# A change to a kernel

A Trainium2 kernel in raw Bass. Each change is traced through the code before it is run; then its result is given, and at the end why.

## The inputs

From the reference program:

~~~python
kernel_name = 'mk_prb_d1_jaxref_r8_d067e6'
~~~

The reference program's inputs, by name, type and shape:

~~~text
L0_attn_x: float32 [2, 1024, 256]
L0_attn_Wq: float32 [256, 2048]
L0_attn_bq: float32 [2048]
L0_attn_Wk: float32 [256, 2048]
L0_attn_bk: float32 [2048]
L0_attn_Wv: float32 [256, 2048]
L0_attn_bv: float32 [2048]
L0_attn_Wo: float32 [2048, 256]
L0_attn_bo: float32 [256]
L0_ffn_gate_W_packed: int32 [2048, 128]
L0_ffn_gate_scales: float32 [2048, 8]
L0_ffn_up_W_packed: int32 [2048, 128]
L0_ffn_up_scales: float32 [2048, 8]
L0_ffn_down_W_packed: int32 [256, 1024]
L0_ffn_down_scales: float32 [256, 64]
~~~

## The kernel

This version passes the check below. Parts that the changes do not touch are left out, as marked.

~~~python
from contextlib import ExitStack
import numpy as np
import concourse.bass as bass
from concourse import mybir
F32, F32R = mybir.dt.float32, mybir.dt.float32r
BF16, I32, F8 = mybir.dt.bfloat16, mybir.dt.int32, mybir.dt.float8e4
ACT = mybir.ActivationFunctionType
ALU = mybir.AluOpType
AX = mybir.AxisListType
P = 128
BATCH, SEQ, DM = 2, 1024, 256
TOK = BATCH * SEQ
HEADS, DH = 16, 128
FF = 2048
QBLOCK = 32
KC = DM // P
NT = TOK // P
N = 512
EPS = 1e-5
SCALE = float(np.float32(1.0) / np.sqrt(np.float32(DH)))
GELU_A, GELU_B = 0.7978845608028654, 0.044715
LOADS = 4
MASKED = -3.0e38
def flat(ap):
    return ap.rearrange("p a b -> p (a b)")
def split_matmul(nc, out, w_hi, w_lo, m_hi, m_lo, start, stop):
    nc.tensor.matmul(out, w_hi, m_hi, start=start, stop=False)
    nc.tensor.matmul(out, w_hi, m_lo, start=False, stop=False)
    return nc.tensor.matmul(out, w_lo, m_hi, start=False, stop=stop)
def wait(eng, sem, count):
    if count > 0:
        eng.wait_ge(sem, count)
def norm_and_ffn(nc, sh, d):
    pass
def attention(nc, sh, d, out):
    NH = BATCH * HEADS
    GROUP = N // (SEQ // HEADS)
    GROUPS = NH // GROUP
    TILES = SEQ // P
    QT = N // P
    LAG = 3
    NJ = FF // P
    TC = TOK // N
    STEPS = NJ * TC
    W6 = 6 * P
    PAIR = 2 * DM
    ps, ident = sh["ps"], sh["ident"]
    xn_hi, xn_lo = sh["xn_hi"], sh["xn_lo"]
    rows_acc = sh["acc"][:].rearrange("p a (t k) -> p (a t) k", k=DM)
    flat_acc = flat(sh["acc"][:])
    S = [ps[:, 0:2, :], ps[:, 2:4, :]]
    O, M = ps[:, 4, :], ps[:, 7, :]
    T = [ps[:, 5, :], ps[:, 6, :]]
    D = [ps[:, 4, :], ps[:, 5, :]]
    WT = flat(ps[:, 6:8, :])[:, 0:W6]
    with ExitStack() as c:
        sb = lambda name, shape, dt: c.enter_context(nc.sbuf_tensor(name, shape, dt))
        sem = lambda name: c.enter_context(nc.semaphore(name))
        minus_one = sh["minus_one"]
        mask_row = sb("mask_row", [P, SEQ], BF16)
        bq, bk, bv, wq_in, kv_in, kv_hi, kv_lo = (
            sh[name] for name in ("bq", "bk", "bv", "wq_in", "kv_in", "kv_hi", "kv_lo"))
        bq_scaled = sb("bq_scaled", [P, HEADS], F32)
        vw_hi, vw_lo = sb("vw_hi", [P, KC, 2 * DH], F32R), sb("vw_lo", [P, KC, 2 * DH], F32R)
        wo_in = sb("wo_in", [P, DM], F32)
        wo_hi, wo_lo = sb("wo_hi", [P, 2, DM], F32R), sb("wo_lo", [P, 2, DM], F32R)
        wq_hi, wq_lo = sb("wq_hi", [P, LOADS, KC, DH], F32R), sb("wq_lo", [P, LOADS, KC, DH], F32R)
        q_all = sb("q_all", [P, GROUP, SEQ // HEADS, HEADS], F32)
        q_hi, q_lo = sb("q_hi", [P, 2, N], F32R), sb("q_lo", [P, 2, N], F32R)
        k_even = [sb(name, [P, N], F32R) for name in ("k_hi_even", "k_lo_even")]
        neg_max, row_sum, inv_sum = (sb(name, [P, 2 * TILES], F32) for name in ("neg_max", "row_sum", "inv_sum"))
        with ExitStack() as early:
            eb = lambda name, shape, dt: early.enter_context(nc.sbuf_tensor(name, shape, dt))
            w_hi, w_lo = eb("w_hi", [P, 4, W6], F32R), eb("w_lo", [P, 4, W6], F32R)
            act_buf = eb("act_buf", [P, 4, N], F32)
            hid_hi, hid_lo = eb("hid_hi", [P, 4, N], F32R), eb("hid_lo", [P, 4, N], F32R)
            raw = eb("raw", [P, 2, W6 // 2], I32)
            scales = eb("scales", [P, NJ, W6 // QBLOCK], F32)
            mag, sgn, codes = eb("mag", [P, W6], I32), eb("sgn", [P, W6], I32), eb("codes", [P, W6], I32)
            w_rows = eb("w_rows", [P, W6], F32)
            xn_rows = eb("xn_rows", [P, 2, 4, DM], F32)
            bo_col, bo_wide, bo_row = eb("bo_col", [P, KC], F32), eb("bo_wide", [P, KC, P], F32), eb("bo_row", [P, DM], F32)
            stats, mean_var = eb("stats", [P, NT, 6], F32), eb("mean_var", [P, NT, 2], F32)
            minus_half, var_eps, rstd, shift = (eb(name, [P, NT], F32) for name in ("minus_half", "var_eps", "rstd", "shift"))
        pt_hi, pt_lo = (sb(name, [P, 42, P], F32R) for name in ("pt_hi", "pt_lo"))
        o_hi, o_lo = sb("o_hi", [P, N], F32R), sb("o_lo", [P, N], F32R)
        k_odd = [sb(name, [P, N], F32R) for name in ("k_hi_odd", "k_lo_odd")]
        k_right = [sb(name, [P, N], F32R) for name in ("k_hi_right", "k_lo_right")]
        probs_all = sb("probs", [P, 26 * P], F32)
        v_hi, v_lo = (sb(name, [P, 2, TILES, DH], F32R) for name in ("v_hi", "v_lo"))
        x_in = [sem(f"x_in{q}") for q in range(5)]
        raw_in = [sem(f"raw_in{s}") for s in range(2)]
        first_scales_in, scales_in, bo_in, bq_in, kv_bias_in = (
            sem(s) for s in ("first_scales_in", "scales_in", "bo_in", "bq_in", "kv_bias_in"))
        first_scales_ready, scales_ready = sem("first_scales_ready"), sem("scales_ready")
        ident_zeroed, ident_made, ident_b_made, consts_set, bq_scaled_done = (
            sem(s) for s in ("ident_zeroed", "ident_made", "ident_b_made", "consts_set", "bq_scaled_done"))
        stats_done, mean_done, eps_done, rstd_done, shift_done = (
            sem(s) for s in ("stats_done", "mean_done", "eps_done", "rstd_done", "shift_done"))
        first_rows_done, rows_done = sem("first_rows_done"), sem("rows_done")
        bo_wide_done, bo_t_done, bo_row_done, bo_added = (
            sem(s) for s in ("bo_wide_done", "bo_t_done", "bo_row_done", "bo_added"))
        xt_done, xt_hi_done, xt_lo_done = sem("xt_done"), sem("xt_hi_done"), sem("xt_lo_done")
        ints_done, codes_done, w_rows_done = sem("ints_done"), sem("codes_done"), sem("w_rows_done")
        wt_done, wt_hi_done, wt_lo_done = sem("wt_done"), sem("wt_hi_done"), sem("wt_lo_done")
        gu_done, sq_done, inner_done, th_done, gated_done, hid_done = (
            sem(s) for s in ("gu_done", "sq_done", "inner_done", "th_done", "gated_done", "hid_done"))
        hid_hi_done, hid_lo_done, down_done, acc_done = (
            sem(s) for s in ("hid_hi_done", "hid_lo_done", "down_done", "acc_done"))
        kv_loaded, wq_loaded = sh["kv_loaded"], sh["wq_loaded"]
        kv_hi_done, kv_lo_done = sh["kv_hi_done"], sh["kv_lo_done"]
        wo_loaded, vw_loaded, vw_hi_done, vw_lo_done = (
            sem(s) for s in ("wo_loaded", "vw_loaded", "vw_hi_done", "vw_lo_done"))
        wq_hi_done, wq_lo_done, qp_done, q_even_done, q_odd_done = (
            sem(s) for s in ("wq_hi_done", "wq_lo_done", "qp_done", "q_even_done", "q_odd_done"))
        wo_hi_done, wo_lo_done = sem("wo_hi_done"), sem("wo_lo_done")
        mask_zeroed, mask_made = sem("mask_zeroed"), sem("mask_made")
        q_hi_done, q_lo_done = sem("q_hi_done"), sem("q_lo_done")
        scores_done, max_done, exp_done, inv_done, probs_done = (
            sem(s) for s in ("scores_done", "max_done", "exp_done", "inv_done", "probs_done"))
        pt_done, pt_hi_done, pt_lo_done = sem("pt_done"), sem("pt_hi_done"), sem("pt_lo_done")
        pv_done, o_hi_done, o_lo_done = sem("pv_done"), sem("o_hi_done"), sem("o_lo_done")
        job_done, job_hi_done, job_lo_done = sem("job_done"), sem("job_hi_done"), sem("job_lo_done")
        last_product_done, last_sum_done, out_stored = (sem(s) for s in ("last_product_done", "last_sum_done", "out_stored"))
        block = c.enter_context(nc.Block())
        FIRST, EARLY, LATE = range(3)
        EVEN = {0: {EARLY: "K0"}, 1: {FIRST: "K1"}, 2: {EARLY: "O0a"}, 3: {LATE: "O0b"}, 4: {EARLY: "V0", LATE: "V1"},
                6: {FIRST: "O1a"}, 7: {FIRST: "O1b"}}
        ODD = {0: {EARLY: "V2"}, 1: {FIRST: "K1"}, 2: {EARLY: "V3"}, 3: {LATE: "O0a"}, 4: {EARLY: "O0b", LATE: "K0"},
               6: {FIRST: "O1a"}, 7: {FIRST: "O1b"}}
        JOBS = {h: ODD if h % 2 else EVEN for h in range(NH)}
        JOBS[0] = {0: {EARLY: "V0"}, 1: {EARLY: "K1"}, 4: {EARLY: "V1"}, 5: {EARLY: "V2"}, 6: {EARLY: "K0"}, 7: {EARLY: "V3"}}
        JOBS[1] = {i: row for i, row in ODD.items() if i not in (0, 2)}
        JOBS[NH - 2] = {**EVEN, 5: {EARLY: "K1+"}, 6: {EARLY: "O1a"}, 7: {EARLY: "O1b"}}
        JOBS[NH - 1] = {0: {EARLY: "V2"}, 1: {FIRST: "V3"}, 2: {FIRST: "O0a", EARLY: "O0b"}, 4: {FIRST: "O1a"}, 5: {FIRST: "O1b"}}
        END = [("O", NH - 1, 1, 0), ("O", NH - 1, 1, 1), ("O", NH - 1, 0, 1), ("O", NH - 1, 0, 0)]
        PV_AT = {0: ((0, "left"),), 3: ((1, "left"),), 4: ((1, "right"),)}
        PV_AT_LAST = {0: ((0, "left"),), 2: ((1, "left"), (1, "right"))}
        Q_AFTER = {1: (0, 1), 2: (2, 3), 4: (4, 5), 5: (6, 7)}
        W_FIRST = {3: (0, 1), 5: (2, 3)}
        LAST_TILES = (4, 5, 6, 7, 1, 2, 3, 0)
        TAIL = {STEPS - 2: ("K", 0, 0)}
        X_AFTER_Q = {2: 1, 6: 2}
        W_AFTER_Q = {3: 0, 5: 1}
        ROWS_AT = {0: (4, 5), 1: (6, 7), 4: (8, 9), 5: (10, 11), 6: (12, 13), 7: (14, 15)}
        STATS_AT, SHIFT_AT = {2: 2, 4: 3}, {0: 1, 3: 2, 5: 3}
        INTS_AT = {0: (1, 0), 1: (1, 2), 5: (2, 0), 6: (2, 2)}
        CODES_AT, CODE_ROWS_AT, RSTDS_AT = {0: 0, 2: 1, 7: 2}, {1: 0, 4: 1}, {2: 2, 4: 3}
        W_AFTER_F = {4 * j - (4 if j == 2 else 6): j for j in range(2, NJ)}
        X_AFTER_F = {0: 3}
        BO_WIDE_AT, BO_ROW_AT = 9, 12
        ADD_BIAS_AT = {10 * g + 13 + part: (g, part) for g in range(TC) for part in range(4)}
        def job_of(h, i, where):
            name = JOBS[h].get(i, {}).get(where)
            if name is None:
                return None
            if name[0] == "K":
                return ("K", h if name == "K1" else h + 1, int(name[1]))
            if name[0] == "V":
                return ("V", h // 2, int(name[1]))
            return ("O", h - 1, int(name[1]), "ab".index(name[2]))
        ORDER = [TAIL[k] for k in sorted(TAIL)]
        ORDER += [job for h in range(NH) for i in range(TILES) for job in (job_of(h, i, w) for w in (FIRST, EARLY, LATE)) if job]
        ORDER += END
        nth = {job: k + 1 for k, job in enumerate(ORDER)}
        nth_hi = {job: k + 1 for k, job in enumerate(j for j in ORDER if j[0] != "O")}
        tile_of = lambda h, i: i if h + 1 < NH else LAST_TILES[i]
        tile_at = lambda s: tile_of(*divmod(s, TILES))
        step_of = lambda h, tile: h * TILES + (tile if h + 1 < NH else LAST_TILES.index(tile))
        banks_of = lambda i: 1 if i < QT else 2
        chunks_before = [0]
        for s in range(NH * TILES):
            chunks_before.append(chunks_before[-1] + banks_of(tile_at(s)))
        chunk_no = lambda s, ch: chunks_before[s] + ch
        probs = lambda s, i: probs_all[:, (0, 5, 11, 18)[i % 4] * P:((0, 5, 11, 18)[i % 4] + i + 1) * P]
        pt_stride = lambda i, ch: 4 if i >= QT and ch == 0 else 3
        pt_first = lambda i, ch: 29 + i if i < QT else 16 * ch + i - QT
        wq_space = [t[:].rearrange("p a b c -> p (a b c)") for t in (wq_hi, wq_lo)]
        def k_of(h, half):
            if half and h + 1 == NH:
                return [t[:, 0:N] for t in wq_space]
            return [t[:] for t in (k_right if half else (k_even, k_odd)[h % 2])]
        def q_of(h, half):
            if half and h + 1 == NH:
                return [t[:, N:2 * N] for t in wq_space]
            return [t[:, half, :] for t in (q_hi, q_lo)]
        q_count = lambda h, half: 2 * h + (half if h + 1 < NH else 1 - half) + 1
        def o_of(h, half):
            return [t[:] for t in (k_right if half == 0 and h + 1 == NH else (o_hi, o_lo))]
        o_parts = lambda h, half: (slice(2 * P, N), slice(0, 2 * P)) if half == 0 and h + 1 == NH else (slice(0, N),)
        def o_count(h, half, part=0):
            return 2 * h + half + 1 if h + 1 < NH else 2 * h + 1 if half else 2 * h + 2 + part
        new_group = lambda h: h % GROUP == GROUP - 1 and h + 1 < NH
        w_first = lambda h, i: [(h + 2) // GROUP * HEADS + n for n in W_FIRST.get(i, ())] if new_group(h + 1) else []
        q_steps = lambda h, i: Q_AFTER.get(i, ()) if new_group(h) else ()
        pv_at = lambda h, i: (PV_AT if h + 1 < NH else PV_AT_LAST).get(i, ()) if h else ()
        o_after = lambda h, i: [m for m, side in pv_at(h, i) if m == 0 or side == "right"]
        eager = lambda h, i: len(pv_at(h, i)) > 0 or (i in (0, 3, 4) and h + 1 < NH) or len(q_steps(h, i)) > 1
        TURNS = [("Q", 0, u) for u in range(8)] + [("F", k, 0) for k in range(STEPS)]
        for h in range(NH):
            for i in range(TILES):
                TURNS.append(("S", h, tile_of(h, i)))
                TURNS += [("Q", h // GROUP + 1, u) for u in q_steps(h, i)]
        place = {turn: k for k, turn in enumerate(TURNS)}
        bank_of = lambda *turn: S[place[turn] % 2]
        slot_of = lambda j: j % 4
        chunk_j = lambda k: k // (2 * TC) * 2 + k % 2
        half_no = lambda p, b: 2 * p + b + 1
        halves_at = lambda k: (((k - 3) // 2, 0) if k % 2 else ((k - 4) // 2, 1)) if k >= 3 else None
        v_view = lambda tile, j: tile[:, :, 2 * j:2 * j + 2, :]
        def pt_blocks(tile, i, ch):
            first, stride, blocks = pt_first(i, ch), pt_stride(i, ch), min(QT, i + 1 - ch * QT)
            return tile[:, first:first + stride * (blocks - 1) + 1:stride, :]
        def pt_keys(tile, m, b):
            i = max(QT * m, b)
            first = pt_first(i, b // QT) + pt_stride(i, b // QT) * (b % QT)
            return flat(tile[:, first:first + QT * (m + 1) - i, :])
        bank_a = bank_of("S", NH - 1, tile_of(NH - 1, TILES - 1))
        bank_b = bank_of("S", NH - 1, tile_of(NH - 1, TILES - 2))
        O_LAST = [bank_a[:, 1, :], bank_b[:, 1, :]]
        elsewhere = {("K", 0, 1): T[1], ("V", 0, 1): O, ("K", 1, 0): O, END[1]: bank_b[:, 0, :], END[3]: bank_a[:, 0, :]}
        LAST_BANKS = [bank_a[:, 0, :], T[0]]
        o_bank = lambda h, half, part: O_LAST[part] if half == 0 and h + 1 == NH else O
        bank_for = lambda job: elsewhere.get(job, M)
        as_v = lambda bank: bank.rearrange("p (t a k) -> p a t k", t=2, a=2)
        def freed_by(job):
            if job in (END[1], END[3], ("K", 0, 1), ("V", 0, 1)):
                return 0
            return max((nth[other] for other in ORDER[:nth[job] - 1] if (other in elsewhere) == (job in elsewhere)), default=0)
        xt_bank = lambda b: 4 + b % KC
        x_tiles = d["x"].rearrange("(t p) k -> p t k", p=P)
        kv_cols = lambda name, first, width: d[name].rearrange("(c p) n -> p c n", p=P)[:, :, first:first + width]
        def store_last(eng, t):
            tile = SEQ // P + t
            eng.wait_ge(last_sum_done, t + 1)
            eng.dma_start(out.rearrange("(t p) k -> p t k", p=P)[:, tile, :], rows_acc[:, tile, :]).then_inc(out_stored, 16)
        @block.sync
        def _(sp):
            def load_x(tiles, arrived):
                sp.dma_start(rows_acc[:, tiles, :], x_tiles[:, tiles, :]).then_inc(arrived, 16)
            def load_raw(j):
                wait(sp, ints_done, j - 1)
                slot = j % 2
                dst = raw[:, slot, :]
                rows, cols = slice(j * P, (j + 1) * P), slice(j * P // 2, (j + 1) * P // 2)
                sp.dma_start(dst[:, 0:P], d["gate"][rows, :]).then_inc(raw_in[slot], 16)
                sp.dma_start(dst[:, P:2 * P], d["up"][rows, :]).then_inc(raw_in[slot], 16)
                sp.dma_start(dst[:, 2 * P:3 * P].rearrange("p (c k) -> p c k", c=2),
                             d["down"].rearrange("(c p) k -> p c k", p=P)[:, :, cols]).then_inc(raw_in[slot], 16)
            def load_scales(first, last, arrived, parts):
                for part in parts:
                    if part < 2:
                        dst, src = scales[:, first:last, 8 * part:8 * part + 8], d[("gate_scales", "up_scales")[part]]
                        src = src.rearrange("(j p) b -> p j b", p=P)[:, first:last, :]
                    else:
                        h = part - 2
                        dst = scales[:, first:last, 16 + 4 * h:20 + 4 * h]
                        src = d["down_scales"][h * P:(h + 1) * P, :].rearrange("p (j b) -> p j b", b=4)[:, first:last, :]
                    sp.dma_start(dst, src).then_inc(arrived, 16)
            def load_q_block(n):
                wait(sp, wq_lo_done, n - LOADS + 1)
                sp.dma_start(wq_in[:, n % LOADS, :, :], kv_cols("wq", n % HEADS * DH, DH)
                             ).then_inc(wq_loaded[n % LOADS], 16)
            def load_vw(pair):
                sp.wait_ge(kv_lo_done, pair + 1)
                for h in (2 * pair, 2 * pair + 1):
                    sp.dma_start(kv_in[:, :, h % 2 * DH:(h % 2 + 1) * DH], kv_cols("wv", h % HEADS * DH, DH)
                                 ).then_inc(vw_loaded, 16)
            def load_wo(h):
                wait(sp, wo_lo_done, h)
                rows = slice(h % HEADS * DH, (h % HEADS + 1) * DH)
                sp.dma_start(wo_in[:], d["wo"][rows, :]).then_inc(wo_loaded, 16)
            def load_kw(pair):
                wait(sp, vw_lo_done, pair)
                sp.dma_start(kv_in[:], kv_cols("wk", pair * 2 * DH % (HEADS * DH), 2 * DH)).then_inc(kv_loaded, 16)
            def store(b):
                for half, ab in ((0, 0), (0, 1), (1, 0), (1, 1)) if b == 0 else [job[2:] for job in END[:3]]:
                    g = b * (SEQ // P // 2) + 2 * half + ab
                    sp.wait_ge(job_lo_done, nth[("O", b * HEADS + HEADS - 1, half, ab)])
                    sp.dma_start(out.rearrange("(t p) k -> p t k", p=P)[:, 2 * g:2 * g + 2, :],
                                 rows_acc[:, 2 * g:2 * g + 2, :]).then_inc(out_stored, 16)
# ... lines 282 to 309 left out
            for h in range(NH):
# ... lines 311 to 316 left out
                if h + 1 < NH:
                    load_wo(h + 1)
                if h % 2 and h + 1 < NH:
                    load_vw((h + 1) // 2)
                if h % 2 == 0 and h // 2 + 1 < NH // 2:
                    load_kw(h // 2 + 1)
            store(1)
# ... lines 324 to 326 left out
        def _(act):
            def wq_high(n):
                act.wait_ge(wq_loaded[n % LOADS], 16 * (n // LOADS + 1))
                wait(act, qp_done, n - LOADS + 1)
                nc.scalar.activation(flat(wq_hi[:, n % LOADS, :, :]), flat(wq_in[:, n % LOADS, :, :]), ACT.Copy
                                     ).then_inc(wq_hi_done, 1)
            def q_evacuate(o, u):
                n = 2 * u + 1
                if u == 0:
                    wait(act, q_lo_done, 2 * GROUP * o)
                act.wait_ge(qp_done, o * HEADS + n + 1)
                dst = q_all[:].rearrange("p m r c -> p (m r) c")[:, :, n:n + 1]
                nc.scalar.activation(dst.rearrange("p a b -> p (a b)"), bank_of("Q", o, u)[:, 1, :], ACT.Identity,
                                     bias=bq_scaled[:, n:n + 1], scale=SCALE).then_inc(q_odd_done, 1)
            def q_ahead(u):
                for n in (2 * u + 4, 2 * u + 5):
                    if n < HEADS:
                        wq_high(n)
            def row(t):
                g = t // 4
                act.wait_ge(shift_done, g + 1)
                wait(act, xt_done, KC * (g - 1))
                nc.scalar.activation(xn_rows[:, g % 2, t % 4, :], rows_acc[:, t, :], ACT.Identity, bias=shift[:, t:t + 1],
                                     scale=rstd[:, t:t + 1]).then_inc(rows_done, 1)
            def xn_high(g):
                for b in (2 * g, 2 * g + 1):
                    act.wait_ge(xt_done, b + 1)
                    nc.scalar.activation(xn_hi[:, b % KC, g * N:(g + 1) * N], ps[:, xt_bank(b), :], ACT.Copy
                                         ).then_inc(xt_hi_done, 1)
            def weights_high(j):
                act.wait_ge(wt_done, j + 1)
                wait(act, down_done, 4 * (j // 2 - 1) * 2)
                nc.scalar.activation(w_hi[:, slot_of(j), :], WT, ACT.Copy).then_inc(wt_hi_done, 1)
            def hid_high(k):
                act.wait_ge(hid_done, k + 1)
                wait(act, down_done, half_no((k - 4) // 2 if k % 2 == 0 else (k - 5) // 2, 1))
                nc.scalar.activation(hid_hi[:, k % 4, :], act_buf[:, k % 4, :], ACT.Copy).then_inc(hid_hi_done, 1)
            def wo_high(h):
                act.wait_ge(wo_loaded, 16 * (h + 1))
                nc.scalar.activation(wo_hi[:, h % 2, :], wo_in[:], ACT.Copy).then_inc(wo_hi_done, 1)
            def vw_high(pair):
                act.wait_ge(vw_loaded, 32 * (pair + 1))
                if pair:
                    act.wait_ge(job_done, nth[("V", pair - 1, 3)])
                nc.scalar.activation(flat(vw_hi[:]), flat(kv_in[:]), ACT.Copy).then_inc(vw_hi_done, 1)
            def kw_high(pair):
                if pair:
                    act.wait_ge(job_done, nth[("K", 2 * pair - 1, 1)])
                act.wait_ge(kv_loaded, 16 * (pair + 1))
                nc.scalar.activation(flat(kv_hi[:]), flat(kv_in[:]), ACT.Copy).then_inc(kv_hi_done, 1)
            def evacuate(job):
                if job is None or job[0] == "O":
                    return
                act.wait_ge(job_done, nth[job])
                if job[0] == "K":
                    _, h, half = job
                    ins = nc.scalar.activation(k_of(h, half)[0], bank_for(job), ACT.Identity,
                                               bias=bk[:, h % HEADS:h % HEADS + 1])
                else:
                    ins = nc.scalar.activation(v_view(v_hi, job[2]), as_v(bank_for(job)), ACT.Copy)
                ins.then_inc(job_hi_done, 1)
            def q_split(h, half):
                if h % GROUP == 0 and half == 0:
                    act.wait_ge(q_even_done, h + GROUP)
                    act.wait_ge(q_odd_done, h + GROUP)
                rows = q_all[:, h % GROUP, half * 32:half * 32 + 32, :].rearrange("p r c -> p (r c)")
                nc.scalar.activation(q_of(h, half)[0], rows, ACT.Copy).then_inc(q_hi_done, 1)
            def pt_high(s):
                i = tile_at(s)
                for ch in range(banks_of(i)):
                    at = chunk_no(s, ch)
                    blocks = min(QT, i + 1 - ch * QT)
                    act.wait_ge(pt_done, at + 1)
                    nc.scalar.activation(
                        pt_blocks(pt_hi, i, ch), T[at % 2][:, 0:blocks * P].rearrange("p (a b) -> p a b", b=P), ACT.Copy
                    ).then_inc(pt_hi_done, 1)
            def o_high(h, half):
                for part, cols in enumerate(o_parts(h, half)):
                    act.wait_ge(pv_done, o_count(h, half, part))
                    nc.scalar.activation(o_of(h, half)[0][:, cols], o_bank(h, half, part)[:, cols], ACT.Identity,
                                         bias=bv[:, h % HEADS:h % HEADS + 1]).then_inc(o_hi_done, 1)
            def exps(s):
                act.wait_ge(max_done, s + 1)
                row = probs(s, tile_at(s))
                nc.scalar.activation(row, row, ACT.Exp,
                                     bias=neg_max[:, s % 16:s % 16 + 1], scale=-1.0,
                                     accum_out=row_sum[:, s % 16:s % 16 + 1]).then_inc(exp_done, 1)
            act.dma_start(rows_acc[:, 2:4, :], x_tiles[:, 2:4, :]).then_inc(x_in[1], 16)
            act.dma_start(wq_in[:, 1, :, :], kv_cols("wq", DH, DH)).then_inc(wq_loaded[1], 16)
            act.dma_start(bq[:], d["bq"]).then_inc(bq_in, 16)
            act.dma_start(rows_acc[:, 8:12, :], x_tiles[:, 8:12, :]).then_inc(x_in[3], 16)
            wq_high(0)
            wq_high(1)
            act.wait_ge(bq_in, 16)
            nc.scalar.activation(bq_scaled[:], bq[:], ACT.Copy, scale=SCALE).then_inc(bq_scaled_done, 1)
            row(2)
            row(3)
            xn_high(0)
            wq_high(2)
            wq_high(3)
            act.wait_ge(bq_scaled_done, 1)
            for u in range(8):
                q_ahead(u)
                q_evacuate(0, u)
                if u == 0:
                    act.wait_ge(first_scales_in, 64)
                    nc.scalar.activation(flat(scales[:, 0:2, :]), flat(scales[:, 0:2, :]), ACT.Copy, scale=64.0
                                         ).then_inc(first_scales_ready, 1)
                if u in X_AFTER_Q:
                    xn_high(X_AFTER_Q[u])
                if u in W_AFTER_Q:
                    weights_high(W_AFTER_Q[u])
                for t in ROWS_AT.get(u, ()):
                    row(t)
                if u == 6:
                    act.wait_ge(scales_in, 64)
                    nc.scalar.activation(flat(scales[:, 2:NJ, :]), flat(scales[:, 2:NJ, :]), ACT.Copy, scale=64.0
                                         ).then_inc(scales_ready, 1)
            for k in range(STEPS):
                act.wait_ge(gu_done, k + 1)
                wait(act, hid_lo_done, k - 3)
                nc.scalar.activation(act_buf[:, k % 4, :], bank_of("F", k, 0)[:, 0, :], ACT.Square,
                                     scale=float(np.sqrt(GELU_B))).then_inc(sq_done, 1)
                if k > 0:
                    hid_high(k - 1)
                act.wait_ge(inner_done, k + 1)
                nc.scalar.activation(act_buf[:, k % 4, :], act_buf[:, k % 4, :], ACT.Tanh, scale=GELU_A
                                     ).then_inc(th_done, 1)
                if k - 1 in X_AFTER_F:
                    xn_high(X_AFTER_F[k - 1])
                if k - 1 in W_AFTER_F:
                    weights_high(W_AFTER_F[k - 1])
                if k == BO_ROW_AT:
                    act.wait_ge(bo_t_done, 1)
                    nc.scalar.activation(bo_row[:], M[:, 0:DM], ACT.Copy).then_inc(bo_row_done, 1)
                if k == STEPS - 8:
                    kw_high(0)
                if k == STEPS - 6:
                    vw_high(0)
                evacuate(TAIL.get(k))
                if k == STEPS - 2:
                    act.wait_ge(wt_done, NJ)
                    q_split(0, 0)
            hid_high(STEPS - 1)
            for s in range(NH * TILES):
                h, i = divmod(s, TILES)
                if s:
                    evacuate(job_of(*divmod(s - 1, TILES), LATE))
                if s >= LAG:
                    pt_high(s - LAG)
                evacuate(job_of(h, i, FIRST))
                if i > 0 and not eager(h, i - 1) or i == 0 and h > 0:
                    exps(s - 1)
                if eager(h, i):
                    exps(s)
                evacuate(job_of(h, i, EARLY))
                if i == 0 and h + 1 < NH:
                    wait(act, scores_done, s)
                    q_split(h, 1)
                for n in w_first(h, i):
                    wq_high(n)
                if i == 2:
                    wo_high(h)
                    if h % 2 and h + 1 < NH:
                        kw_high((h + 1) // 2)
                    if h % 2 == 0 and h:
                        vw_high(h // 2)
                if i == 5 and not new_group(h) and h + 1 < NH:
                    act.wait_ge(scores_done, s)
                    q_split(h + 1, 0)
                if i == 6 and new_group(h):
                    q_split(h + 1, 0)
                if i == 3 and h + 2 == NH:
                    q_split(h + 1, 1)
                for m in o_after(h, i):
                    o_high(h - 1, m)
                for u in q_steps(h, i):
                    q_evacuate(h // GROUP + 1, u)
                    for n in (2 * u + 4, 2 * u + 5):
                        if n < HEADS:
                            wq_high((h + 1) // GROUP * HEADS + n)
            exps(NH * TILES - 1)
            pt_high(NH * TILES - 3)
            pt_high(NH * TILES - 2)
            pt_high(NH * TILES - 1)
            o_high(NH - 1, 1)
            o_high(NH - 1, 0)
            store_last(act, 1)
        @block.gpsimd
        def _(pool):
            def low(dst, src, high, high_done, count, done):
                pool.wait_ge(high_done, count)
                nc.gpsimd.tensor_tensor(dst, src, high.bitcast(F32), ALU.subtract).then_inc(done, 1)
            def vw_low(pair):
                low(flat(vw_lo[:]), flat(kv_in[:]), flat(vw_hi[:]), vw_hi_done, pair + 1, vw_lo_done)
            def kw_low(pair):
                low(flat(kv_lo[:]), flat(kv_in[:]), flat(kv_hi[:]), kv_hi_done, pair + 1, kv_lo_done)
            def wq_low(n):
                slot = n % LOADS
                low(flat(wq_lo[:, slot, :, :]), flat(wq_in[:, slot, :, :]), flat(wq_hi[:, slot, :, :]), wq_hi_done, n + 1,
                    wq_lo_done)
            def q_low(h, half):
                rows = q_all[:, h % GROUP, half * 32:half * 32 + 32, :].rearrange("p r c -> p (r c)")
                low(q_of(h, half)[1], rows, q_of(h, half)[0], q_hi_done, q_count(h, half), q_lo_done)
            def rstds(g):
                pool.wait_ge(eps_done, g + 1)
                tiles = slice(4 * g, 4 * g + 4)
                nc.gpsimd.tensor_tensor(rstd[:, tiles], var_eps[:, tiles], minus_half[:, tiles], ALU.pow
                                        ).then_inc(rstd_done, 1)
            def make_codes(j):
                pool.wait_ge(ints_done, j + 1)
                wait(pool, w_rows_done, j)
                nc.gpsimd.tensor_tensor(codes[:], mag[:], sgn[:], ALU.add).then_inc(codes_done, 1)
            def make_rows(j):
                pool.wait_ge(codes_done, j + 1)
                wait(pool, wt_done, j)
                if j == 0:
                    pool.wait_ge(first_scales_ready, 1)
                if j == 2:
                    pool.wait_ge(scales_ready, 1)
                values = codes[:].bitcast(F8).rearrange("p (b k four) -> p b k four", k=QBLOCK, four=4)[:, :, :, 0]
                scale = scales[:, j:j + 1, :].rearrange("p a b -> p b a").to_broadcast([P, W6 // QBLOCK, QBLOCK])
                nc.gpsimd.tensor_tensor(w_rows[:].rearrange("p (b k) -> p b k", k=QBLOCK), values, scale, ALU.mult
                                        ).then_inc(w_rows_done, 1)
            def add_bias(g, part):
                pool.wait_ge(bo_row_done, 1)
                pool.wait_ge(acc_done, half_no(g * (TC + 1) + TC, 1))
                row = rows_acc[:, 4 * g + part, :]
                nc.gpsimd.tensor_tensor(row, row, bo_row[:], ALU.add).then_inc(bo_added, 1)
            nc.gpsimd.memset(sh["ident_b"][:], 0.0).then_inc(sh["masks_zeroed"], 1)
            pool.wait_ge(sh["masks_zeroed"], 1)
            nc.gpsimd.affine_select(out=sh["ident_b"][:], in_=sh["ident_b"][:], compare_op=ALU.not_equal, fill=1.0, base=0,
                                    pattern=[[-1, P]], channel_multiplier=1).then_inc(ident_b_made, 1)
            nc.gpsimd.memset(ident[:], 0.0).then_inc(ident_zeroed, 1)
            nc.gpsimd.memset(minus_half[:], -0.5).then_inc(consts_set, 1)
            nc.gpsimd.memset(minus_one[:], -1.0).then_inc(consts_set, 1)
            pool.wait_ge(ident_zeroed, 1)
            nc.gpsimd.affine_select(out=ident[:], in_=ident[:], compare_op=ALU.not_equal, fill=1.0, base=0,
                                    pattern=[[-1, P]], channel_multiplier=1).then_inc(ident_made, 1)
            nc.gpsimd.memset(mask_row[:], 0.0).then_inc(mask_zeroed, 1)
            pool.wait_ge(mask_zeroed, 1)
            nc.gpsimd.affine_select(out=mask_row[:, SEQ - P:SEQ], in_=mask_row[:, SEQ - P:SEQ], compare_op=ALU.is_ge,
                                    fill=MASKED, base=0, pattern=[[-1, P]], channel_multiplier=1
                                    ).then_inc(mask_made, 1)
            wq_low(0)
            pool.wait_ge(consts_set, 2)
            rstds(0)
            wq_low(1)
            rstds(1)
            wq_low(2)
            wq_low(3)
            for u in range(8):
                for n in (2 * u + 4, 2 * u + 5):
                    if n < HEADS:
                        wq_low(n)
                if u in CODES_AT:
                    make_codes(CODES_AT[u])
                if u in CODE_ROWS_AT:
                    make_rows(CODE_ROWS_AT[u])
                if u in RSTDS_AT:
                    rstds(RSTDS_AT[u])
            for k in range(STEPS):
                j = 2 + k // 4
                if k % 4 == 0 and 2 < j < NJ:
                    make_codes(j)
                if k % 4 == 1 and j < NJ:
                    make_rows(j)
                if k == STEPS - 2:
                    pool.wait_ge(wt_done, NJ)
                    q_low(0, 0)
                pool.wait_ge(hid_hi_done, k + 1)
                wait(pool, down_done, half_no((k - 4) // 2 if k % 2 == 0 else (k - 5) // 2, 1))
                nc.gpsimd.tensor_tensor(hid_lo[:, k % 4, :], act_buf[:, k % 4, :], hid_hi[:, k % 4, :].bitcast(F32), ALU.subtract
                                        ).then_inc(hid_lo_done, 1)
                if k in ADD_BIAS_AT:
                    add_bias(*ADD_BIAS_AT[k])
                if k == STEPS - 8:
                    kw_low(0)
                if k == STEPS - 5:
                    vw_low(0)
            for s in range(NH * TILES):
                h, i = divmod(s, TILES)
                at = slice(s % 16, s % 16 + 1)
                if i == 6 and new_group(h):
                    q_low(h + 1, 0)
                pool.wait_ge(exp_done, s + 1)
                nc.gpsimd.tensor_tensor(inv_sum[:, at], row_sum[:, at], minus_one[:], ALU.pow).then_inc(inv_done, 1)
                pool.wait_ge(inv_done, s + 1)
                row = probs(s, tile_of(h, i))
                nc.gpsimd.tensor_tensor(row, row, inv_sum[:, at].to_broadcast([P, (tile_of(h, i) + 1) * P]),
                                        ALU.mult).then_inc(probs_done, 1)
                if i == 0 and h + 1 < NH:
                    q_low(h, 1)
                if i == 2:
                    low(wo_lo[:, h % 2, :], wo_in[:], wo_hi[:, h % 2, :], wo_hi_done, h + 1, wo_lo_done)
                    if h % 2 and h + 1 < NH:
                        kw_low((h + 1) // 2)
                    if h % 2 == 0 and h:
                        vw_low(h // 2)
                for n in w_first(h, i):
                    wq_low(n)
                if i == 3 and h + 2 == NH:
                    q_low(h + 1, 1)
                if i == 4 and not new_group(h) and h + 1 < NH:
                    q_low(h + 1, 0)
        @block.vector
        def _(dve):
            def statistics(first, last):
                for t in range(first, last):
                    if t in (0, 2) or t >= 4 and t % 4 == 0:
                        dve.wait_ge(x_in[t // 2 if t < 4 else t // 4 + 1], 16)
                    nc.vector.bn_stats(stats[:, t, :], rows_acc[:, t, :]).then_inc(stats_done, 1)
            def variances(g):
                for t in range(4 * g, 4 * g + 4):
                    dve.wait_ge(stats_done, t + 1)
                    nc.vector.bn_aggr(mean_var[:, t, :], stats[:, t, :]).then_inc(mean_done, 1)
                dve.wait_ge(mean_done, 4 * g + 4)
                nc.vector.tensor_scalar(var_eps[:, 4 * g:4 * g + 4], mean_var[:, 4 * g:4 * g + 4, 1], EPS, None,
                                        ALU.add).then_inc(eps_done, 1)
            def shifts(g):
                dve.wait_ge(rstd_done, g + 1)
                tiles = slice(4 * g, 4 * g + 4)
                nc.vector.scalar_tensor_tensor(shift[:, tiles], mean_var[:, tiles, 0], -1.0, rstd[:, tiles], ALU.mult, ALU.mult
                                               ).then_inc(shift_done, 1)
            def first_rows():
                for t in range(2):
                    nc.vector.scalar_tensor_tensor(
                        xn_rows[:, 0, t, :], rows_acc[:, t, :], mean_var[:, t, 0:1], rstd[:, t:t + 1].to_broadcast([P, DM]),
                        ALU.subtract, ALU.mult).then_inc(first_rows_done, 1)
            def xn_low(g):
                for b in (2 * g, 2 * g + 1):
                    ch = b % KC
                    dve.wait_ge(xt_hi_done, b + 1)
                    nc.vector.tensor_tensor(xn_lo[:, ch, g * N:(g + 1) * N], ps[:, xt_bank(b), :],
                                            xn_hi[:, ch, g * N:(g + 1) * N].bitcast(F32), ALU.subtract
                                            ).then_inc(xt_lo_done, 1)
            def integer(j, part):
                slot = j % 2
                if part == 0:
                    dve.wait_ge(raw_in[slot], j // 2 * 48 + 48)
                    wait(dve, codes_done, j)
                dst = mag if part < 2 else sgn
                pairs = dst[:].rearrange("p (k two) -> p k two", two=2)
                first, op0, second, op1 = (
                    (7, ALU.bitwise_and, 2, ALU.logical_shift_left), (2, ALU.logical_shift_right, 28, ALU.bitwise_and),
                    (8, ALU.bitwise_and, 4, ALU.logical_shift_left), (128, ALU.bitwise_and, None, None))[part]
                if second is None:
                    ins = nc.vector.tensor_scalar(pairs[:, :, part % 2], raw[:, slot, :], first, None, op0)
                else:
                    ins = nc.vector.tensor_scalar(pairs[:, :, part % 2], raw[:, slot, :], first, second, op0, op1)
                if part == 3:
                    ins.then_inc(ints_done, 1)
            def weights_low(j):
                dve.wait_ge(wt_hi_done, j + 1)
                nc.vector.tensor_tensor(w_lo[:, slot_of(j), :], WT, w_hi[:, slot_of(j), :].bitcast(F32), ALU.subtract
                                        ).then_inc(wt_lo_done, 1)
            def add_down(p, b):
                tc = p % TC
                if p == tc * (TC + 1) + 2 * TC:
                    dve.wait_ge(bo_added, 4 * tc + 4)
                dve.wait_ge(down_done, half_no(p, b))
                sums = flat_acc[:, (2 * tc + b) * PAIR:(2 * tc + b + 1) * PAIR]
                nc.vector.tensor_tensor(sums, D[b], sums, ALU.add).then_inc(acc_done, 1)
            def evacuate(job):
                if job is None:
                    return
                if job[0] == "K":
                    _, h, half = job
                    dve.wait_ge(job_hi_done, nth_hi[job])
                    k_hi, k_lo = k_of(h, half)
                    ins = nc.vector.scalar_tensor_tensor(k_lo, bank_for(job), bk[:, h % HEADS:h % HEADS + 1],
                                                         k_hi.bitcast(F32), ALU.add, ALU.subtract)
                elif job[0] == "V":
                    dve.wait_ge(job_hi_done, nth_hi[job])
                    ins = nc.vector.tensor_tensor(v_view(v_lo, job[2]), as_v(bank_for(job)),
                                                  v_view(v_hi, job[2]).bitcast(F32), ALU.subtract)
                else:
                    _, h, half, ab = job
                    dve.wait_ge(job_done, nth[job])
                    g = h // HEADS * (SEQ // P // 2) + 2 * half + ab
                    sums = flat_acc[:, g * PAIR:(g + 1) * PAIR]
                    ins = nc.vector.tensor_tensor(sums, bank_for(job), sums, ALU.add)
                ins.then_inc(job_lo_done, 1)
            def wq_low(n):
                dve.wait_ge(wq_hi_done, n + 1)
                slot = n % LOADS
                nc.vector.tensor_tensor(
                    flat(wq_lo[:, slot, :, :]), flat(wq_in[:, slot, :, :]), flat(wq_hi[:, slot, :, :]).bitcast(F32),
                    ALU.subtract).then_inc(wq_lo_done, 1)
            def q_evacuate(o, u):
                n = 2 * u
                dve.wait_ge(qp_done, o * HEADS + n + 1)
                dst = q_all[:].rearrange("p m r c -> p (m r) c")[:, :, n:n + 1]
                nc.vector.tensor_scalar(dst.rearrange("p a b -> p (a b)"), bank_of("Q", o, u)[:, 0, :], bq[:, n:n + 1],
                                        SCALE, ALU.add, ALU.mult).then_inc(q_even_done, 1)
            def q_step(o, u):
                if u == 0:
                    dve.wait_ge(q_lo_done, 2 * GROUP * o)
                    dve.wait_ge(wq_lo_done, o * HEADS + LOADS)
                q_evacuate(o, u)
                for n in (2 * u + 4, 2 * u + 5):
                    if n < HEADS:
                        wq_low(o * HEADS + n)
            def pt_low(s, ch):
                i = tile_at(s)
                at = chunk_no(s, ch)
                blocks = min(QT, i + 1 - ch * QT)
                dve.wait_ge(pt_hi_done, at + 1)
                nc.vector.tensor_tensor(
                    pt_blocks(pt_lo, i, ch), T[at % 2][:, 0:blocks * P].rearrange("p (a b) -> p a b", b=P),
                    pt_blocks(pt_hi, i, ch).bitcast(F32), ALU.subtract).then_inc(pt_lo_done, 1)
            def o_low(h, half):
                for part, cols in enumerate(o_parts(h, half)):
                    dve.wait_ge(o_hi_done, o_count(h, half, part))
                    hi, lo = (t[:, cols] for t in o_of(h, half))
                    nc.vector.scalar_tensor_tensor(lo, o_bank(h, half, part)[:, cols], bv[:, h % HEADS:h % HEADS + 1],
                                                   hi.bitcast(F32), ALU.add, ALU.subtract).then_inc(o_lo_done, 1)
# ... lines 744 to 769 left out
            for k in range(STEPS):
# ... lines 771 to 774 left out
                nc.vector.scalar_tensor_tensor(at, at, 1.0, gate, ALU.add, ALU.mult).then_inc(inner_done, 1)
                if k and k < STEPS - 1 and halves_at(k - 1):
                    add_down(*halves_at(k - 1))
                dve.wait_ge(th_done, k + 1)
# ... lines 779 to 798 left out
            for s in range(NH * TILES):
                h, i = divmod(s, TILES)
                if s:
                    evacuate(job_of(*divmod(s - 1, TILES), LATE))
                if s >= LAG:
                    for ch in range(banks_of(tile_at(s - LAG))):
                        pt_low(s - LAG, ch)
                evacuate(job_of(h, i, FIRST))
                dve.wait_ge(scores_done, s + 1)
                tile, width = tile_of(h, i), (tile_of(h, i) + 1) * P
                nc.vector.tensor_tensor_reduce(
                    probs(s, tile), flat(bank_of("S", h, tile))[:, 0:width], mask_row[:, SEQ - width:SEQ],
                    -1.0, -MASKED, ALU.add, ALU.min, neg_max[:, s % 16:s % 16 + 1]).then_inc(max_done, 1)
                evacuate(job_of(h, i, EARLY))
                if s == 1:
                    add_down(*halves_at(STEPS + 1))
# ... lines 815 to 819 left out
            def pt_lows(s):
                for ch in range(banks_of(tile_at(s))):
                    pt_low(s, ch)
# ... lines 823 to 830 left out
            for t in range(2):
                dve.wait_ge(last_product_done, t + 1)
                row = rows_acc[:, SEQ // P + t, :]
                nc.vector.tensor_tensor(row, LAST_BANKS[t][:, 0:DM], row, ALU.add).then_inc(last_sum_done, 1)
        @block.tensor
        def _(pe):
            def bank_free(*turn):
                if place[turn] < 2:
                    return
                kind, a, b = TURNS[place[turn] - 2]
                if kind == "S":
                    pe.wait_ge(max_done, step_of(a, b) + 1)
                elif kind == "F":
                    pe.wait_ge(hid_done, a + 1)
                else:
                    pe.wait_ge(q_even_done, a * GROUP + b + 1)
                    pe.wait_ge(q_odd_done, a * GROUP + b + 1)
            def idle(products):
                for _ in range(products):
                    nc.tensor.matmul(M[:, 0:P], sh["ident_b"][:], sh["ident_b"][:], start=True, stop=True)
            def transpose_xn(g):
                wait(pe, xt_lo_done, KC * g)
                for t in range(4):
                    if g == 0 and t < 2:
                        pe.wait_ge(first_rows_done, t + 1)
                    else:
# ... lines 857 to 863 left out
            def transpose_weights(j):
                pe.wait_ge(w_rows_done, j + 1)
                wait(pe, wt_lo_done, j)
                for b in range(6):
                    last = nc.tensor.transpose(WT[:, b * P:(b + 1) * P], w_rows[:, b * P:(b + 1) * P], ident[:])
                last.then_inc(wt_done, 1)
# ... lines 870 to 897 left out
            def project_k(h, half):
                pe.wait_ge(kv_lo_done, h // 2 + 1)
                first = h // HEADS * SEQ + half * N
                part, cols = slice(h % 2 * DH, (h % 2 + 1) * DH), slice(first, first + N)
                for ch in range(KC):
                    last = split_matmul(nc, bank_for(("K", h, half)), kv_hi[:, ch, part], kv_lo[:, ch, part], xn_hi[:, ch, cols],
                                        xn_lo[:, ch, cols], ch == 0, ch == KC - 1)
                return last
            def project_v(pair, j):
                pe.wait_ge(vw_lo_done, pair + 1)
                for t in range(2):
                    first = pair * 2 // HEADS * SEQ + (2 * j + t) * P
                    part = slice(first, first + P)
                    for ch in range(KC):
                        last = split_matmul(nc, bank_for(("V", pair, j))[:, t * 2 * DH:(t + 1) * 2 * DH], xn_hi[:, ch, part],
                                            xn_lo[:, ch, part], vw_hi[:, ch, :], vw_lo[:, ch, :], ch == 0, ch == KC - 1)
                return last
# ... lines 915 to 928 left out
            def run(job):
                if job is None:
                    return
                wait(pe, job_lo_done, freed_by(job))
                last = {"K": project_k, "V": project_v, "O": output}[job[0]](*job[1:])
                if job != END[3]:
                    last.then_inc(job_done, 1)
# ... lines 936 to 946 left out
            def first_q_step():
                for v in range(2):
                    pe.wait_ge(wq_lo_done, v + 1)
                    for ch in range(KC):
                        pe.wait_ge(xt_hi_done, ch + 1)
                        for w in (wq_hi, wq_lo):
                            nc.tensor.matmul(bank_of("Q", 0, 0)[:, v, :], w[:, v, ch, :], xn_hi[:, ch, 0:N],
                                             start=ch == 0 and w is wq_hi, stop=False)
                for v in range(2):
                    for ch in range(KC):
# ... lines 957 to 963 left out
                bank_free("S", h, tile)
# ... lines 965 to 975 left out
                    last = split_matmul(nc, bank_of("S", h, tile)[:, bank, 0:width], hi[:, cols], lo[:, cols],
                                        keys_hi[:, 0:width], keys_lo[:, 0:width], True, True)
# ... lines 978 to 1006 left out
            def last_left():
                h = NH - 1
                for bank, newest, tiles, blocks in ((O_LAST[0], 3, (2, 3), (0, 1, 2, 3)), (O_LAST[1], 0, (0, 1), (0, 1))):
                    pe.wait_ge(pt_lo_done, chunk_no(step_of(h, newest), 0) + 1)
                    for b in blocks:
                        first = max(b, tiles[0])
                        keys = slice(pt_first(first, 0) + 3 * b, pt_first(first, 0) + 3 * b + tiles[1] + 1 - first)
                        last = split_matmul(nc, bank[:, first * P:(tiles[1] + 1) * P], v_hi[:, h % 2, b, :], v_lo[:, h % 2, b, :],
                                            flat(pt_hi[:, keys, :]), flat(pt_lo[:, keys, :]), b == blocks[0], b == blocks[-1])
                    last.then_inc(pv_done, 1)
# ... lines 1017 to 1048 left out
            for s in range(NH * TILES):
                h, i = divmod(s, TILES)
                if s >= LAG:
                    transposes(s - LAG)
                run(job_of(h, i, FIRST))
                scores(s)
                run(job_of(h, i, EARLY))
                if s == 1:
                    down(*halves_at(STEPS + 1))
                    down(*halves_at(STEPS + 2))
                for m, side in pv_at(h, i):
                    with_v(h - 1, m, side)
                run(job_of(h, i, LATE))
                for u in q_steps(h, i):
                    q_step(h // GROUP + 1, u)
# ... lines 1064 to 1072 left out
def layer(nc, d, out):
    with ExitStack() as c:
        sb = lambda name, shape, dt: c.enter_context(nc.sbuf_tensor(name, shape, dt))
        sh = {
            "xn_hi": sb("xn_hi", [P, KC, TOK], F32R), "xn_lo": sb("xn_lo", [P, KC, TOK], F32R),
            "acc": sb("acc", [P, KC, TOK], F32), "ident": sb("ident", [P, P], F32),
            "ps": c.enter_context(nc.psum_tensor("ps", [P, 8, N], F32)),
        }
        sem = lambda name: c.enter_context(nc.semaphore(name))
# ... lines 1082 to 1091 left out
def kernel(**inputs):
# ... lines 1093 to 1104 left out
    for short, (name, shape) in names.items():
        a = np.ascontiguousarray(inputs[name])
        if shape is not None:
            a = a.reshape(shape)
        elif a.ndim == 1:
            a = np.ascontiguousarray(a.reshape(-1, P).T)
        arrays[f"in_{short}"] = a
        d[short] = nc.dram_tensor(f"in_{short}", a.shape, mybir.dt.from_np(a.dtype), kind="ExternalInput").ap()
    out = nc.dram_tensor("out", (TOK, DM), F32, kind="ExternalOutput").ap()
# ... lines 1114 to 1117 left out
~~~

## The check

Each version is built for the chip and then run in the instruction-level simulator with its race detector on. The run must end, and the outputs must be finite and agree with the reference within bounds. A version can fail by a data race, a semaphore race, a deadlock, NaN or inf, wrong values, a read of memory that it has not written, or a refusal by the build. The simulator fills memory that was never written with NaN and refuses most reads of bytes that still belong to an earlier tile.

## Change 1, to the kernel above

~~~diff
--- before.py
+++ after.py
@@ -124,19 +124,20 @@
         last_product_done, last_sum_done, out_stored = (sem(s) for s in ("last_product_done", "last_sum_done", "out_stored"))
         block = c.enter_context(nc.Block())
         FIRST, EARLY, LATE = range(3)
-        EVEN = {0: {EARLY: "K0"}, 1: {FIRST: "K1"}, 2: {EARLY: "O0a"}, 3: {LATE: "O0b"}, 4: {EARLY: "V0", LATE: "V1"},
+        EVEN = {0: {EARLY: "K0"}, 1: {FIRST: "K1"}, 2: {EARLY: "V0"}, 3: {LATE: "O0a"}, 4: {EARLY: "O0b", LATE: "V1"},
                 6: {FIRST: "O1a"}, 7: {FIRST: "O1b"}}
         ODD = {0: {EARLY: "V2"}, 1: {FIRST: "K1"}, 2: {EARLY: "V3"}, 3: {LATE: "O0a"}, 4: {EARLY: "O0b", LATE: "K0"},
                6: {FIRST: "O1a"}, 7: {FIRST: "O1b"}}
         JOBS = {h: ODD if h % 2 else EVEN for h in range(NH)}
-        JOBS[0] = {0: {EARLY: "V0"}, 1: {EARLY: "K1"}, 4: {EARLY: "V1"}, 5: {EARLY: "V2"}, 6: {EARLY: "K0"}, 7: {EARLY: "V3"}}
-        JOBS[1] = {i: row for i, row in ODD.items() if i not in (0, 2)}
+        JOBS[0] = {0: {EARLY: "V0"}, 1: {EARLY: "K1"}, 4: {EARLY: "V1"}, 6: {EARLY: "K0"}, 7: {EARLY: "V2"}}
+        JOBS[1] = {i: row for i, row in ODD.items() if i}
         JOBS[NH - 2] = {**EVEN, 5: {EARLY: "K1+"}, 6: {EARLY: "O1a"}, 7: {EARLY: "O1b"}}
         JOBS[NH - 1] = {0: {EARLY: "V2"}, 1: {FIRST: "V3"}, 2: {FIRST: "O0a", EARLY: "O0b"}, 4: {FIRST: "O1a"}, 5: {FIRST: "O1b"}}
         END = [("O", NH - 1, 1, 0), ("O", NH - 1, 1, 1), ("O", NH - 1, 0, 1), ("O", NH - 1, 0, 0)]
         PV_AT = {0: ((0, "left"),), 3: ((1, "left"),), 4: ((1, "right"),)}
         PV_AT_LAST = {0: ((0, "left"),), 2: ((1, "left"), (1, "right"))}
         Q_AFTER = {1: (0, 1), 2: (2, 3), 4: (4, 5), 5: (6, 7)}
+        VW_AT = 5
         W_FIRST = {3: (0, 1), 5: (2, 3)}
         LAST_TILES = (4, 5, 6, 7, 1, 2, 3, 0)
         TAIL = {STEPS - 2: ("K", 0, 0)}
@@ -489,8 +490,8 @@
                     wo_high(h)
                     if h % 2 and h + 1 < NH:
                         kw_high((h + 1) // 2)
-                    if h % 2 == 0 and h:
-                        vw_high(h // 2)
+                if i == VW_AT and h % 2 and h + 1 < NH:
+                    vw_high((h + 1) // 2)
                 if i == 5 and not new_group(h) and h + 1 < NH:
                     act.wait_ge(scores_done, s)
                     q_split(h + 1, 0)
@@ -621,8 +622,8 @@
                     low(wo_lo[:, h % 2, :], wo_in[:], wo_hi[:, h % 2, :], wo_hi_done, h + 1, wo_lo_done)
                     if h % 2 and h + 1 < NH:
                         kw_low((h + 1) // 2)
-                    if h % 2 == 0 and h:
-                        vw_low(h // 2)
+                if i == VW_AT and h % 2 and h + 1 < NH:
+                    vw_low((h + 1) // 2)
                 for n in w_first(h, i):
                     wq_low(n)
                 if i == 3 and h + 2 == NH:
~~~

### Trace

1. The diff, in order.
- `EVEN`: "V0" moves from (4, EARLY) to (2, EARLY). "O0a" moves from (2, EARLY) to (3, LATE), and "O0b" from (3, LATE) to (4, EARLY). This touches `v_hi`/`v_lo`, bank M (`ps[:, 7, :]`), `o_hi`/`o_lo`, `job_done`, `job_hi_done` and `job_lo_done`.
- `JOBS[0]`: "V2" moves from 5 to 7, and "V3" leaves head 0.
- `JOBS[1]`: row 2 of `ODD` is kept, so "V3" of pair 0 runs at (1, 2).
- `VW_AT = 5` is a new constant.
- ACT: `vw_high` moves from even h at i=2 to odd h at i=5, with the pair becoming (h+1)//2. It touches `vw_hi`, `kv_in` and `vw_hi_done`.
- Pool: `vw_low` moves in the same way and touches `vw_lo` and `vw_lo_done`.

2. Job numbering. `ORDER`, `nth` and `nth_hi` are computed from `JOBS`, so the counts move with the tables. ACT and DVE each call `evacuate` for FIRST, EARLY and (one step later) LATE, in the same order as `run` on PE. `JOBS[NH - 2]` takes the new `EVEN` and overrides 5, 6 and 7; 5 was empty, so no job is lost. Even h=2 now lists K0, K1, V0, O0a, O0b, V1, O1a, O1b, the same eight jobs. Pair 0 gets V0, V1 and V2 in head 0 and V3 in head 1, so all four are present. The numbering is sound.

3. `vw_hi` reuse. Does the earlier `vw_high(1)` at (1, 5) overwrite weights that a V job of pair 0 still needs? It holds `act.wait_ge(job_done, nth[("V", pair - 1, 3)])`. V3 of pair 0 now runs at (1, 2), before step 5 on PE, so the wait is met without PE needing pair 1. PE increments `job_done` on V3's last matmul, and matmuls complete in order. `vw_low` on Pool follows `vw_hi_done`, so `vw_lo` is ordered too. This closes on that `wait_ge`.

4. `kv_in` sharing. At h=1, `load_vw(1)` waits `kv_lo_done` >= 2, which `kw_low(1)` gives at (1, 2). `vw_high(1)` at i=5 waits `vw_loaded` >= 64, reached after two more 16-increments. At h=2, `load_kw(2)` waits `vw_lo_done` >= 2, now reached at (1, 5). The overwriting load remains behind the last reader. The last trip is odd h=29, with pair 15; `h + 1 < NH` excludes h=31. Pairs 0 to 15 are each made once, pair 0 by the unchanged `vw_high(0)`.

5. Could `vw_high` at i=5 block on SP? `load_wo(h + 1)` needs `wo_lo_done` >= h+1, done by Pool at i=2, and `load_vw` needs `kv_lo_done` from i=2. Both precede i=5. SP lines between `for h` and `load_wo` are left out. At h=7 they may hold Q-block loads; `load_q_block` of block n needs block n-4's low part, and for local block 15 that is block 11, made at u=3, i=2. No cycle shows.

6. The O jobs. "O0a" at (3, LATE) and "O0b" at (4, EARLY) read `o_hi`/`o_lo` of half 0. The next writers are `o_high(h - 1, 1)` and `o_low`, triggered by `pv_done` of half 1's right part, which PE issues after `run(job_of(h, i, EARLY))` at i=4. The read therefore precedes the increment on PE. `ODD` uses the same positions, but what closes it is the `pv_done` wait in `o_high`.

7. V3 of pair 0 at (1, 2). Its readers are head 0's right half at (1, 4), and later head 1. `evacuate` runs on ACT and DVE in step 2. Whether `with_v` waits for it is in lines left out. Nothing printed shows that read failing.

8. `v_hi` reuse by the moved V0. The tile is `[P, 2, TILES, DH]`, and `v_view(tile, j)` is `tile[:, :, 2 * j:2 * j + 2, :]`: both heads, key tiles 2j and 2j+1. There is no pair index, so V(1, 0) overwrites key tiles 0 and 1 of heads 0 and 1. Who reads those last? Head 1's values are used during h=2, by `with_v(h - 1, m, side)` from `PV_AT = {0: ((0, "left"),), 3: ((1, "left"),), 4: ((1, "right"),)}`.

9. Which key tiles does (1, "left") take? The body of `with_v` is left out. Query half 1 is tiles 4 to 7, and causal attention needs key blocks 0 to 7, so blocks 0 and 1 must enter through left or right. In the passing version V0 ran at (4, EARLY), ahead of the right part at (4), with no printed read guard in `evacuate`. `last_left` uses blocks 0 to 3 for a left side, and `pt_keys` splits blocks by `b // QT`. So left holds blocks 0 to 3, read on PE at i=3.

10. The new order on PE for h=2, s=18 and 19. At s=18, `run` issues V(1, 0) into M and increments `job_done`. At s=19 come `transposes(16)`, `scores(19)`, then `with_v(1, 1, "left")`, reading `v_hi[:, 1, 0:4, :]`. Meanwhile ACT at s=18 does `pt_high(15)`, `exps(17)`, `evacuate(V0)`: after `act.wait_ge(job_done, nth[job])` it writes `v_view(v_hi, 0)`, including head 1's tiles 0 and 1. DVE then writes `v_lo` after `job_hi_done`.

11. Does anything order the two? For the read to come first, ACT would need a wait on a PE increment after s=19's left product; its only wait is `job_done` from s=18, before that product. For the write to come first, PE would need `job_hi_done` or `job_lo_done` at V0's count. The next printed such wait is `run` of O0a at (3, LATE), after `pv_at`. `bank_free` at s=19 waits `max_done` of s=17, which precedes the V0 evacuation on DVE. The transposed probabilities of head 1 finish with `pt_low(15)`, issued on DVE at s=18 before V0's evacuation. So the accesses to `v_hi` and `v_lo` are unordered. If the writes were in fact first, head 1's second half would be multiplied by pair 1's values.

12. How often: V0 sits at (2, EARLY) in every even head from h=2 to 30, and the following left product is at i=3 each time. h=0 is spared because `pv_at` is empty there. V1 still sits at (4, LATE), after both half-1 products, so it keeps its order.

13. Weighing. The weight-buffer moves hold by their waits. The moved V0 overwrites the previous pair's key tiles 0 and 1 one step before their last reader, with no semaphore between ACT/DVE and PE. The race detector is expected to report this at h=2, ahead of any output comparison; wrong values are the consequence behind it. The residual doubt is the unseen waits in `with_v`, which could only turn the race into ordered wrong data.

Verdict before the run: it fails with a data race (chance of passing: 4 in 100).

### Result

The version failed with a data race.

~~~text
RaceCondition: Single-core race (core 0)
WRITE(v_hi) without proper synchronization with prior op READ(v_hi) which is PE instruction #2219, but this WRITE is only synchronized with PE instructions through #2213.
Prior Instruction I-10399 :  PE Matmult out=[dt.float32@ps_set+2048:[[4096, 128], [1, 512]]] in=[dt.float32r@pt_lo_set:[[5376, 128], [1, 512]], dt.float32r@v_hi_set+1024:[[2048, 128], [1, 128]]] start_tensor_calc=False stop_tensor_calc=False tile_size=(128, 128) tile_position=(0, 0) 
Current Instruction I-1225 : ACT Activation wait:S[job_done]>=16 out=[dt.float32r@v_hi_set:[[2048, 128], [1024, 2], [1, 256]]] in=[dt.float32@ps_set+3584:[[4096, 128], [128, 2], [256, 2], [1, 128]], 0, 1, 0] func=ActivationFunctionType.Copy  update:S[job_hi_done]++1
~~~

## Trying a fix

Step 10 found it: `job_done` >= 16 is V(1, 0), run at (2, EARLY). One transpose and three score products after PE #2213, #2219 is the second product of `with_v(1, 1, "left")`, still reading `v_hi_set+1024`. V0 belongs at (3, LATE), after that product.

~~~diff
--- before.py
+++ after.py
@@ -125,5 +125,5 @@
         block = c.enter_context(nc.Block())
         FIRST, EARLY, LATE = range(3)
-        EVEN = {0: {EARLY: "K0"}, 1: {FIRST: "K1"}, 2: {EARLY: "V0"}, 3: {LATE: "O0a"}, 4: {EARLY: "O0b", LATE: "V1"},
+        EVEN = {0: {EARLY: "K0"}, 1: {FIRST: "K1"}, 2: {EARLY: "O0a"}, 3: {LATE: "V0"}, 4: {EARLY: "O0b", LATE: "V1"},
                 6: {FIRST: "O1a"}, 7: {FIRST: "O1b"}}
         ODD = {0: {EARLY: "V2"}, 1: {FIRST: "K1"}, 2: {EARLY: "V3"}, 3: {LATE: "O0a"}, 4: {EARLY: "O0b", LATE: "K0"},
~~~

PE issues the left product before `run` of LATE, so V0's `job_done` increment covers those reads for ACT, and `job_hi_done` carries that to DVE. "O0a" returns to its passing place and "O0b" stays where `ODD` has it. V0 remains ahead of its old place at (4, EARLY). `JOBS[NH - 2]` inherits the repair and the counts recompute. The remaining doubt is a wait in left-out lines, or a later fault of the weight moves that the race hid. Chance of passing: 88 in 100.

The patched version passed the check.

The run confirms the new place for V0 (the patched version was not run on a chip). It cures the fault: V0's `job_done` now follows the left product's reads. V0 gives up its place before that product. `VW_AT` and the V2 and V3 moves stay, and passed together. That #2213 is V0's last matmul follows from the wait for `job_done` >= 16, which V0's last product increments. That one transpose and three score products come next is likely only: the bodies of `transposes` and `with_v` and part of `scores` are left out.

## Why change 1 failed

The rule, from the code and message: overwriting a tile that another engine reads must be ordered after the last reads of the old values, here by a wait of the writing engine. Before the change, V0 at (4, EARLY) was issued after the left product, so V0's own `job_done` covered that read; the skill's TensorE page says MATMULs complete in program order. A chip would be exposed too, since its engines synchronise only through semaphores: head 1 could be multiplied by pair 1's values (not run).

The trace in hindsight. Steps 8 to 11 decided it, and hold: the missing pair index, then V0's `job_done` preceding the left product. Steps 9 to 11 leaned on the left-out body of `with_v`, and step 5 on left-out SP lines. The message settles that the left product reads head 1's tile 0 and that ACT's write is not ordered after it. What step 7 left open is closed by a printed line: `run` of O0a at (3, LATE) waits `job_lo_done` through `freed_by`, which covers V3 before the right part at i=4. The patched version keeps the weight-buffer moves that steps 3 and 4 cleared, and passes with them. Wrong values were not seen in a run.

To carry over. When a job that refills a shared buffer moves earlier in a schedule table, or a reader of that buffer moves later, list the buffer's last readers on other engines and check that some count that the overwriting engine waits for, the job's own or another, still comes after them.
